# A change to a kernel

A Trainium2 kernel in raw Bass. Each change is traced through the code before it is run; then its result is given, and at the end why.

## The inputs

The reference program's inputs, by name, type and shape:

~~~text
L0_attn_a_x: float32 [8, 512, 512]
L0_attn_a_W_x: float32 [160, 512]
L0_attn_a_W_dt: float32 [512, 128]
L0_attn_a_b_dt: float32 [512]
L0_attn_a_A_log: float32 [512, 16]
L0_attn_a_D_param: float32 [512]
L0_attn_b_Wq: float32 [512, 512]
L0_attn_b_bq: float32 [512]
L0_attn_b_Wk: float32 [128, 512]
L0_attn_b_bk: float32 [128]
L0_attn_b_Wv: float32 [128, 512]
L0_attn_b_bv: float32 [128]
L0_attn_b_Wo: float32 [512, 512]
L0_attn_b_bo: float32 [512]
L0_ffn_gate_w: float32 [64, 512]
L0_ffn_w_gate: float32 [64, 512, 352]
L0_ffn_w_up: float32 [64, 512, 352]
L0_ffn_w_down: float32 [64, 352, 512]
L0_ffn_sw_gate: float32 [512, 704]
L0_ffn_sw_up: float32 [512, 704]
L0_ffn_sw_down: float32 [704, 512]
~~~

## The kernel

This version passes the check below. Parts that the changes do not touch are left out, as marked.

~~~python
from contextlib import ExitStack
import numpy as np
import concourse.bass as bass
from concourse import mybir
FP32 = mybir.dt.float32
BF16 = mybir.dt.bfloat16
I32 = mybir.dt.int32
ALU = mybir.AluOpType
ACT = mybir.ActivationFunctionType
AXIS_X = mybir.AxisListType.X
P = 128
BATCH, SEQ, H = 8, 512, 512
T = BATCH * SEQ
NT = T // P
QT = SEQ // P
HC = H // P
NSTATE, DT_RANK = 16, 128
HEADS, KV_HEADS, HEAD = 16, 4, 32
KV = KV_HEADS * HEAD
# ... lines 20 to 33 stand in the diff
NSTEP = BATCH * STEPS
HB = 4
SC = (SHARED + P - 1) // P
LAST_S = SHARED - (SC - 1) * P
OUT = 3
IC = 3
LAST_I = INTER - 2 * P
COLS = P * QT * (QT + 1) // 2
OFFSET = [P * t * (t + 1) // 2 for t in range(QT)]
# ... lines 43 to 49 stand in the diff
    def __init__(self, prog, name, keys, by=1, shared=False):
        self.shared = shared
        self.sem = prog.ctx.enter_context(prog.nc.semaphore(name))
        self.name, self.by, self.keys, self.sent = name, by, list(keys), 0
# ... lines 54 to 56 left out
    def up(self, *key):
        assert self.shared or self.keys[self.sent:self.sent + 1] == [key], (self.name, key, self.sent)
        self.sent += 1
        return self.sem, self.by
# ... lines 61 to 64 left out
        self.made = Signal(prog, name + "_made", products)
        self.taker = {k: e for k, e in takes}
        self.taken_by = {e: Signal(prog, f"{name}_taken_{e}", [k for k, by in takes if by == e])
                         for e in ("act", "dve")}
    def bank(self, *key):
        return self.banks[self.index[key] % len(self.banks)]
# ... lines 71 to 78 left out
    def wait_ge(self, signal, *key):
        value = signal.value[key]
        if self.past.get(signal.name, 0) < value:
            self.past[signal.name] = value
            self.engine.wait_ge(signal.sem, value)
    def wait_bank(self, ring, *key):
        before = ring.before(*key)
        if before is not None:
            self.wait_ge(ring.taken(*before), *before)
class Arena:
    def __init__(self, base):
        self.base, self.at = base, 0
    def cut(self, shape, dt=FP32):
        n = int(np.prod(shape))
        words = n if dt in (FP32, I32) else (n + 1) // 2
        words = (words + 7) // 8 * 8
        assert self.at + words <= ARENA, (self.at, words)
        view = self.base[:, self.at:self.at + words]
        self.at += words
        if dt != FP32:
            view = view.bitcast(dt)
        view = view[:, 0:n]
        if len(shape) == 2:
            view = view.rearrange("p (a b) -> p a b", a=shape[0])
        if len(shape) == 3:
            view = view.rearrange("p (a b c) -> p a b c", a=shape[0], b=shape[1])
        return view
def over(ap, axis, n):
    v = ap.unsqueeze(axis)
    shape = list(v.shape)
    shape[axis] = n
    return v.to_broadcast(shape)
# ... lines 111 to 157 left out
def scan_plan():
    plan = [("x_in", 0), ("scan_w",)]
    for step in prepare_steps(0):
        plan += step
    plan += [("x_in", 1), ("ff_w", 0), ("decay_w",), ("bc_in", 0), ("bc_in", 1)]
    coming, beside = iter(()), iter(())
# ... lines 164 to 208 left out
    done = [i for i in plan if i[0] in ("sg", "silu", "su", "hid", "fetch", "sd", "so")]
    return plan, done
def unit_list(m, done):
    begun = set(done)
    units = []
    for q in range(BATCH):
# ... lines 215 to 217 left out
            units.append([i for i in u if i not in begun])
        for t in range(QT):
# ... lines 220 to 226 stand in the diff
    plan += [("xt_in", m, q) for q in range(fronted, min(fronted + 2, BATCH))]
    if fronted == 0:
# ... lines 229 to 235 left out
    def spend(n):
        out = []
        while n > 0 and units and quad_of(units[-1]) in ready:
            out += units.pop()
            n -= 1
        return out
    def front(q):
        for step in front_steps(m, q):
# ... lines 244 to 248 left out
    if fronted == 0:
        fronts = fronts[1:]
        for step in front(0):
# ... lines 252 to 275 stand in the diff
    plan += [("xturn", m, 0), ("gather", m, nx)]
    left = len(units)
# ... lines 278 to 297 left out
    plan = [("xa_in", 0), ("attn_w",)]
# ... lines 299 to 312 left out
    for step in project(0):
# ... lines 314 to 316 left out
    coming = iter(())
# ... lines 318 to 339 left out
class Program:
    def __init__(self, nc, ctx, dram):
        self.nc, self.ctx, self.d = nc, ctx, dram
        self.signals = []
# ... lines 344 to 351 stand in the diff
            self.plan += stage + [("barrier", i)]
        self.memory(Arena(base))
        self.semaphores(stages)
    def memory(self, sb):
        self.ident, self.half = sb.cut([P]), sb.cut([8])
# ... lines 357 to 361 left out
        after = sb.at
        self.scan_memory(sb)
        sb.at = after
        self.ff_xnT[0][BATCH - 1] = sb.cut([HC, BANK])
        self.rest_memory(sb, 0)
        sb.at = start
        self.attention_memory(sb)
        sb.at = start
# ... lines 370 to 407 left out
    def rest_memory(self, sb, m):
        f = self.ff[m]
# ... lines 410 to 438 stand in the diff
        f["sg"], f["hid"] = sb.cut([INTER]), sb.cut([INTER])
        f["hT"] = [sb.cut([IC, PAIR]) for _ in range(2)]
# ... lines 441 to 460 left out
    def counter(self, name, *kinds, parts=None, by=1, where=None):
        keys = self.keys(*kinds, parts=parts)
        return Signal(self, name, [k for k in keys if where is None or where(*k)], by)
# ... lines 464 to 474 stand in the diff
        self.rings = []
# ... lines 476 to 504 left out
        self.x1_added = sig("x1_added", "x1", parts=range(QT))
# ... lines 506 to 509 left out
        self.y_copied = sig("y_copied", "xn_out", by=16, where=lambda m, q: q >= DIRECT[m])
        self.xt_in = [sig(f"xt_in{s}", "xt_in", by=16, where=lambda m, q, s=s: q % 2 == s) for s in range(2)]
        self.so_in = [sig(f"so_in{s}", "fetch", by=16,
                          where=lambda m, q, t, s=s: q < DIRECT[m] and (q * QT + t) % OUT == s) for s in range(OUT)]
        self.so_stored = [sig(f"so_out{s}", "so", by=16,
                              where=lambda m, q, t, s=s: q < DIRECT[m] and (q * QT + t) % OUT == s)
                          for s in range(OUT)]
        adds = [("so", *i[1:]) if i[0] == "so" else ("give", *i[1:]) for i in self.plan
                if i[0] == "give" or i[0] == "so" and i[2] >= DIRECT[i[1]]]
# ... lines 519 to 536 stand in the diff
        self.down_in = [sig(f"down_in{r}", "w_down", parts=range(2), by=16,
                            where=lambda m, e, i, r=r: e % RING_W[m] == r) for r in range(5)]
# ... lines 539 to 542 left out
        self.xa_in = [sig(f"xa_in{s}", "xa_in", by=16, where=lambda b, s=s: b % NXA == s) for s in range(NXA)]
# ... lines 544 to 555 left out
        _, m, q = n
# ... lines 557 to 572 left out
        mine = [k for k, in self.keys("apply") if self.norm(k)[1] is self.norm(n)[1]]
        i = mine.index(n)
        return mine[i - 1] if i else None
def tensor_engine(p, eng):
    nc, bank, PE = p.nc, p.bank, Queue(eng)
# ... lines 578 to 583 left out
        ring = p.ring_of(n)
        out, xn = bank[ring.bank("turn", n, c)], p.norm(n)[1]
# ... lines 586 to 594 left out
        ring, s = p.rings[0], b % 2
# ... lines 596 to 607 left out
        ring = p.rings[0]
# ... lines 609 to 615 left out
        first = g == 0 and c == 0
# ... lines 617 to 631 left out
        ring = p.ring_of(f)
        xnT, gw = p.ff_xnT[m][q], p.ff[m]["gw"]
        logits = bank[ring.bank("gate", m, q)][:, 0:QT * E].rearrange("p (t e) -> p t e", t=QT)
# ... lines 635 to 643 left out
        ring, f = p.ring_with("sg", m, q, j), p.ff[m]
# ... lines 645 to 668 left out
        ring, f, xnT = p.ring_with("su", m, q, j), p.ff[m], p.ff_xnT[m][q]
# ... lines 670 to 675 left out
    def shared_down(m, q, t):
        ring, f = p.ring_with("sd", m, q, t), p.ff[m]
        out = bank[ring.bank("sd", m, q, t)]
        PE.wait_bank(ring, "sd", m, q, t)
        up = p.ring_with("su", m, q, SC - 1)
        PE.wait_ge(up.taken_by["dve"], "su", m, q, SC - 1)
        for j in range(SC):
            rows = slice(0 if j < SC - 1 else P - LAST_S, P)
# ... lines 684 to 704 stand in the diff
        for c in range(HC):
            i = nc.tensor.transpose(out[:, c * PAIR:(c + 1) * PAIR], cols[:, c, :], p.ident)
        i.then_inc(*ring.made.up("xturn", m, k))
    def expert_up(m, k):
        ring, f, nw = p.rings[1 + 2 * m], p.ff[m], RING_W[m]
# ... lines 710 to 714 left out
        for w, made in ((0, p.gate_made), (1, p.up_made)):
# ... lines 716 to 732 left out
        ring, f, nw = p.rings[1 + 2 * m], p.ff[m], RING_W[m]
# ... lines 734 to 746 left out
        ring = p.rings[2]
# ... lines 748 to 756 left out
        ring = p.rings[2]
# ... lines 758 to 774 left out
        ring = p.rings[2]
# ... lines 776 to 786 left out
        ring, b = p.rings[2], n // REP
# ... lines 788 to 797 left out
    def attn_out(b, t):
        ring = p.rings[2]
# ... lines 800 to 802 left out
        for r in range(REP):
            i = nc.tensor.matmul(out[:, :], p.yT[:, r, t * P:(t + 1) * P], p.wo[:, r, :],
# ... lines 805 to 812 stand in the diff
            work[kind](*key)
def vector_engine(p, eng):
    nc, bank, V = p.nc, p.bank, Queue(eng)
# ... lines 816 to 821 left out
        x, _, (st, mv, _) = p.norm(n)
# ... lines 823 to 838 left out
        x, xn, (_, mv, rstd) = p.norm(n)
        before = p.norm_before(n)
# ... lines 841 to 882 left out
        ring, f = p.ring_with("su", m, q, j), p.ff[m]
# ... lines 884 to 893 left out
    def shared_out(m, q, t):
        ring, i = p.ring_with("sd", m, q, t), q * QT + t
        so, out = p.ff[m]["so"][i % OUT], bank[ring.bank("sd", m, q, t)]
# ... lines 897 to 901 left out
        else:
            wait_so_free(m, i)
            nc.vector.tensor_copy(so, out[:, :]).then_inc(*ring.taken_by["dve"].up("sd", m, q, t))
    def wait_so_free(m, i):
        if i >= OUT:
# ... lines 907 to 909 left out
            else:
# ... lines 911 to 937 stand in the diff
            i = nc.vector.max(out=f["top"][:, t, :], in_=score[:, t, 0:E])
        i.then_inc(*p.routed.up(m, q, "top"))
        V.wait_ge(p.routed, m, q, "top")
        nc.vector.tensor_copy(f["six"][:, :, 0:TOPK], f["top"][:, :, 0:TOPK]).then_inc(*p.routed.up(m, q, "six"))
        V.wait_ge(p.routed, m, q, "six")
        for t in range(QT):
            i = nc.vector.match_replace(out=marked[:, t, :], in_to_replace=f["six"][:, t, :],
# ... lines 945 to 1013 stand in the diff
        f = p.ff[m]
# ... lines 1015 to 1018 left out
        nc.vector.tensor_tensor(out=f["hid"], in0=f["sg"], in1=bank[2][:, 0:INTER],
                                op=ALU.mult).then_inc(*p.hidden.up(m, k))
# ... lines 1021 to 1023 left out
        ring = p.rings[2]
# ... lines 1025 to 1033 left out
        ring = p.rings[2]
# ... lines 1035 to 1053 left out
    def probs_flipped(n, c, j):
        if j != 1:
            return
        ring = p.rings[2]
# ... lines 1058 to 1060 left out
        first, width = TURNED_AT[1], (QT - 1) * P
# ... lines 1062 to 1064 left out
    def x3(b, t):
        ring, x = p.rings[2], p.xa[b % NXA]
        V.wait_ge(p.biased, b)
        V.wait_ge(ring.made, "wo", b, t)
        nc.vector.tensor_tensor(out=x[:, t, :], in0=x[:, t, :], in1=bank[ring.bank("wo", b, t)][:, :],
# ... lines 1070 to 1076 stand in the diff
        if kind in work:
            work[kind](*key)
def scalar_engine(p, eng):
    nc, bank, A = p.nc, p.bank, Queue(eng)
# ... lines 1081 to 1086 left out
        ring = p.ring_of(n)
# ... lines 1088 to 1097 left out
        ring, rows = p.rings[0], 2 * NSTATE
# ... lines 1099 to 1104 left out
        ring = p.rings[0]
# ... lines 1106 to 1110 left out
        ring, s = p.rings[0], b % 2
# ... lines 1112 to 1122 left out
        nc.scalar.activation(soft, soft, ACT.Exp, scale=-1.0).then_inc(*p.soft_exp.up(b, h))
# ... lines 1124 to 1126 left out
        nc.scalar.activation(soft, soft, ACT.Ln, bias=1.0).then_inc(*p.soft_ln.up(b, h))
# ... lines 1128 to 1141 left out
    def logit(m, q):
        f = p.ff[m]
# ... lines 1144 to 1150 stand in the diff
        ring, f = p.ring_with("sg", m, q, j), p.ff[m]
        n = P if j < SC - 1 else LAST_S
        A.wait_ge(ring.made, "sg", m, q, j)
        if (q, j) != (0, 0):
            before = ("su", m, q, j - 1) if j else ("su", m, q - 1, SC - 1)
            A.wait_ge(p.ring_with(*before).taken_by["dve"], *before)
# ... lines 1157 to 1165 stand in the diff
        if k > 0:
            A.wait_ge(p.hidden, m, k - 1)
        nc.scalar.activation(f["sg"], bank[1][:, 0:INTER], ACT.Silu).then_inc(*p.gated.up(m, k))
# ... lines 1169 to 1175 left out
    def give(m, k, half):
        ring, f, ny = p.rings[1 + 2 * m], p.ff[m], RING_Y[m]
        e, mine = 2 * k + half, slice(half * CAP, (half + 1) * CAP)
# ... lines 1179 to 1201 left out
        ring = p.rings[2]
# ... lines 1203 to 1205 left out
        first, width = TURNED_AT[FLIPS[j][0]], sum((QT - kb) * P for kb in FLIPS[j])
# ... lines 1207 to 1209 left out
        ring = p.rings[2]
# ... lines 1211 to 1222 left out
def pool_engine(p, eng):
    nc, G = p.nc, Queue(eng)
# ... lines 1225 to 1228 left out
        nc.gpsimd.affine_select(out=p.ident, in_=p.ident, compare_op=ALU.not_equal, fill=1.0, base=0,
                                pattern=[[-1, P]], channel_multiplier=1).then_inc(*p.consts_set.up(1))
# ... lines 1231 to 1238 left out
        _, _, (_, mv, out) = p.norm(n)
# ... lines 1240 to 1248 left out
    def feed(k):
        b, g, c = step_of(k)
        n = b * GROUPS + g
        G.wait_ge(p.dtx_ready, b, 1)
        G.wait_ge(p.b_in[n % 2], n)
        if k >= HB:
            G.wait_ge(p.y_summed, k - HB)
        nc.gpsimd.tensor_tensor(out=p.hb[k % HB], in0=over(p.dtx[b % 2][:, c, :], 1, NG), in1=p.bb[n % 2],
# ... lines 1257 to 1293 stand in the diff
            G.wait_ge(p.added, p.adds[i - 1])
        nc.gpsimd.indirect_dma_start(
            out=p.d["out" if m else "y"][:, :], out_offset=bass.IndirectOffsetOnAxis(ap=ids, axis=0), in_=rows,
            in_offset=None, bounds_check=T + CAP - 1, oob_is_err=True,
            compute_op=ALU.add).then_inc(*p.added.up(key))
    def shared_sum(m, q, t):
        if q < DIRECT[m]:
            return
        ring, i, f = p.ring_with("sd", m, q, t), q * QT + t, p.ff[m]
        G.wait_ge(ring.taken_by["dve"], "sd", m, q, t)
        G.wait_ge(p.y_copied, m, q)
# ... lines 1305 to 1313 stand in the diff
            mine = [k for k in p.so_stored[s].keys if k[0] == m]
            G.wait_ge(p.so_stored[s], *mine[-1])
# ... lines 1316 to 1322 stand in the diff
            oob_is_err=True).then_inc(*p.xe_in[s].up(m, k))
    def give(m, k, half):
        e, f = 2 * k + half, p.ff[m]
        if half:
            G.wait_ge(p.rings[1 + 2 * m].taken_by["act"], "down", m, k)
        else:
            G.wait_ge(p.scaled, m, k, half)
# ... lines 1330 to 1333 left out
        nc.gpsimd.affine_select(out=p.amask[:, SEQ - P:], in_=p.amask[:, SEQ - P:], compare_op=ALU.is_ge, fill=NEG,
                                base=0, pattern=[[-1, P]], channel_multiplier=1).then_inc(*p.amask_set.up(1))
    def bias(b):
# ... lines 1337 to 1339 left out
        nc.gpsimd.tensor_tensor(out=x, in0=x, in1=over(p.bo, 1, QT), op=ALU.add).then_inc(*p.biased.up(b))
    def divide(k):
        n, t = k // QT, QT - 1 - k % QT
        width = (t + 1) * P
        own = p.pr[n % 2][:, :, OFFSET[t]:OFFSET[t] + width]
        G.wait_ge(p.inverted, k)
# ... lines 1346 to 1352 stand in the diff
            work[kind](*key)
def sync_engine(p, eng):
    nc, d, SP = p.nc, p.d, Queue(eng)
# ... lines 1356 to 1362 stand in the diff
        return view[:, b * QT:(b + 1) * QT, :]
    def constants():
        SP.wait_ge(p.consts_set, 1)
    def barrier(i):
# ... lines 1367 to 1380 left out
        if i == 2:
            for b in range(BATCH - NXA, BATCH):
                SP.wait_ge(p.x3_stored[b % NXA], b, QT - 1)
        eng.drain().then_inc(*p.stage_done.up(i, 4))
        SP.wait_ge(p.stage_done, i, 4)
    def x_in(b):
        s = b % 2
        if b >= 2:
# ... lines 1389 to 1394 stand in the diff
        nc.sync.dma_start(p.wdt, d["wdtT"]).then_inc(*p.scan_w.up(1))
# ... lines 1396 to 1419 left out
    def x1(b):
        SP.wait_ge(p.x1_added, b, QT - 1)
        nc.sync.dma_start(tokens(x1_v, b), p.xin[b % 2]).then_inc(*p.x1_stored[b % 2].up(b))
# ... lines 1423 to 1429 stand in the diff
    def fetch(m, q, t):
        if q >= DIRECT[m]:
# ... lines 1432 to 1443 left out
        ring, i = p.ring_with("sd", m, q, t), q * QT + t
# ... lines 1445 to 1447 left out
    def xt_in(m, q):
        s = q % 2
        if q >= 2 and (m, q - 2) in p.xt_in[s].value:
            SP.wait_ge(p.normed, ("F", m, q - 2))
            if q - 2 >= DIRECT[m]:
                SP.wait_ge(p.y_copied, m, q - 2)
# ... lines 1454 to 1463 stand in the diff
        if e >= nw:
            SP.wait_ge(p.up_made, m, (e - nw) // 2)
# ... lines 1466 to 1468 left out
    def w_down(m, e):
# ... lines 1470 to 1472 left out
        if e >= nw:
            SP.wait_ge(p.rings[1 + 2 * m].made, "down", m, (e - nw) // 2)
# ... lines 1475 to 1494 stand in the diff
        nc.sync.dma_start(p.xa[b % NXA], tokens(y_v[0], b)).then_inc(*p.xa_in[b % NXA].up(b))
# ... lines 1496 to 1506 left out
    def x3(b, t):
        if t == QT - 1:
            SP.wait_ge(p.rings[2].taken_by["dve"], "wo", b, t)
# ... lines 1510 to 1516 stand in the diff
            work[kind](*key)
def build(nc, dram):
    with ExitStack() as ctx:
# ... lines 1520 to 1522 left out
        def _(eng):
            tensor_engine(p, eng)
        @block.vector
        def _(eng):
# ... lines 1527 to 1540 left out
    inv = f(10000.0) ** (f(-2.0) * np.arange(HEAD // 2, dtype=f) / f(HEAD))
# ... lines 1542 to 1544 left out
def lay_out(inputs):
# ... lines 1546 to 1548 left out
    return {
# ... lines 1550 to 1558 left out
        "w_gate": c(g["L0_ffn_w_gate"]), "w_up": c(g["L0_ffn_w_up"]), "w_down": c(g["L0_ffn_w_down"]),
        "sw_gate": c(g["L0_ffn_sw_gate"]), "sw_up": c(g["L0_ffn_sw_up"]), "sw_down": c(g["L0_ffn_sw_down"]),
# ... lines 1561 to 1567 stand in the diff
        dram[n] = nc.dram_tensor(f"scratch_{n}", shape, FP32).ap()
# ... lines 1569 to 1578 left out
~~~

## The check

Each version is built for the chip and then run in the instruction-level simulator with its race detector on. The run must end, and the outputs must be finite and agree with the reference within bounds. A version can fail by a data race, a semaphore race, a deadlock, NaN or inf, wrong values, a read of memory that it has not written, or a refusal by the build. The simulator fills memory that was never written with NaN and refuses most reads of bytes that still belong to an earlier tile.

## Change 1, to the kernel above

~~~diff
--- before.py
+++ after.py
@@ -20,14 +20,17 @@
 REP = HEADS // KV_HEADS
 E, TOPK, INTER, CAP = 64, 6, 352, 64
 SHARED = 2 * INTER
-SLOTS = E * CAP
 PAIR = 2 * CAP
 NPAIR = E // 2
+ROW = H + E
+PICKS = CAP // 8
+LAST_PICK = 2 * PICKS - 2
+NQP = BATCH // 2
 EPS = 1e-5
 NEG = -1e30
 SCALE = float(1.0 / np.sqrt(np.float32(HEAD)))
 BANK = 512
-ARENA = 52800
+ARENA = 52928
 NG = 2
 GROUPS = NSTATE // NG
 STEPS = GROUPS * HC
@@ -43,7 +46,7 @@
 TURNED_AT = [sum((QT - i) * P for i in range(j)) for j in range(QT)]
 FLIPS = ((0,), (1,), (2, 3))
 NXA, NSC = 3, 6
-DIRECT = (8, 4)
+DIRECT = (6, 5)
 RING_W, RING_X, RING_Y = (5, 4), (3, 2), (4, 2)
 BESIDE_SCAN = 7
 class Signal:
@@ -220,7 +223,7 @@
             u = [("fetch", m, q, t + 1)] * (t < QT - 1) + [("sd", m, q, t), ("so", m, q, t)]
             units.append([i for i in u if i not in begun])
     return [u for u in units if any(i[0] in ("silu", "hid", "so") for i in u)]
-def rest_plan(m, fronted, done, early, front_at):
+def rest_plan(m, fronted, done, early):
     nw, nx = RING_W[m], RING_X[m]
     ahead = nw - 2
     plan = [("route_w", m)]
@@ -252,24 +255,20 @@
             plan += step
     for q in range(BATCH):
         coming = list(front(fronts[q])) if q < len(fronts) else []
-        cut = [coming[:3], coming[3:]] if coming else []
-        if q == 0 or not coming:
-            pass
-        for step in range(4):
-            plan += [(f"route{step}", m, q)]
-            if cut and step in front_at:
-                for s in cut.pop(0):
-                    plan += s
-            plan += spend(early[step])
-        for part in cut:
-            for s in part:
-                plan += s
+        plan += [("route0", m, q)]
+        for step in coming[:3]:
+            plan += step
+        plan += spend(early[0])
+        plan += [("route1", m, q)]
+        for step in coming[3:]:
+            plan += step
+        plan += spend(early[1])
+        if q % 2:
+            plan += [("fold", m, q // 2)] + spend(early[2])
         if q == 1:
             plan += [i for e in range(ahead) for i in (("w_up", m, e), ("w_down", m, e))]
-    plan += [("table", m)]
-    plan += spend(2)
-    plan += [("lists", m)]
-    plan += spend(2)
+    plan += [("merge", m)] + spend(2)
+    plan += [("lists", m)] + spend(2)
     plan += [("turnover", m)]
     plan += [("gather", m, p) for p in range(nx)]
     plan += [i for e in range(ahead, nw) for i in (("w_up", m, e), ("w_down", m, e))]
@@ -344,8 +343,8 @@
         base = ctx.enter_context(nc.sbuf_tensor("arena", [P, ARENA], FP32))
         self.bank = [ctx.enter_context(nc.psum_tensor(f"bank{i}", [P, BANK], FP32)) for i in range(8)]
         scan, done = scan_plan()
-        first = rest_plan(0, BESIDE_SCAN, done, (1, 0, 1, 1), (1, 3))
-        second = rest_plan(1, 0, [], (1, 1, 1, 2), (1, 2))
+        first = rest_plan(0, BESIDE_SCAN, done, (1, 0, 1))
+        second = rest_plan(1, 0, [], (3, 3, 1))
         stages = [scan, first, attention_plan(), second]
         self.plan = [("constants",)]
         for i, stage in enumerate(stages):
@@ -410,29 +409,23 @@
         f["tok2"] = sb.cut([NPAIR], I32)
         f["wts"] = sb.cut([NPAIR])
         f["tok1"] = sb.cut([E], I32)
-        f["xe"] = [sb.cut([H]) for _ in range(RING_X[m])]
+        f["xe"] = [sb.cut([ROW]) for _ in range(RING_X[m])]
         f["ye"] = [f["spare"]] + [sb.cut([H]) for _ in range(RING_Y[m] - 1)]
         def weights():
             return sb.cut([HC, INTER]), sb.cut([HC, INTER]), sb.cut([IC, H])
         f["ring"] = [weights() for _ in range(RING_W[m] - 2)]
         region = sb.at
-        f["tri"], f["ones"] = sb.cut([P], BF16), sb.cut([P], BF16)
-        f["trif"] = sb.cut([P])
-        f["token"] = sb.cut([NT])
-        f["first"] = sb.cut([E])
-        f["pad"] = sb.cut([E, 2])
         f["xt"] = [sb.cut([QT, H]) for _ in range(2)]
         f["xn"] = sb.cut([QT, H])
-        f["score"], f["marked"] = sb.cut([QT, E + 2]), sb.cut([QT, E + 2])
-        f["mask"], f["seen"] = sb.cut([QT, E], BF16), sb.cut([E], BF16)
-        f["small"] = sb.cut([3, QT])
-        f["top"], f["six"], f["best"] = (sb.cut([QT, 8]) for _ in range(3))
-        f["valid"], f["code"] = sb.cut([QT, E]), sb.cut([QT, E])
-        f["where"] = [sb.cut([QT, 8], I32) for _ in range(2)]
-        f["equal"] = sb.cut([QT * TOPK, E])
-        f["pair"] = [sb.cut([QT, TOPK, 2]) for _ in range(2)]
-        f["tab2"], f["tab1"] = sb.cut([NPAIR, 2]), sb.cut([E, 2])
-        f["zero"] = sb.cut([H])
+        f["score"] = [sb.cut([QT, E + 2]) for _ in range(2)]
+        f["marked"] = sb.cut([QT, E + 2])
+        f["mask"] = [sb.cut([QT, E]) for _ in range(2)]
+        f["less"], f["sum"], f["inv"] = (sb.cut([QT]) for _ in range(3))
+        f["top"], f["six"] = (sb.cut([QT, 8]) for _ in range(2))
+        f["rank"], f["code"], f["list"] = (sb.cut([SEQ]) for _ in range(3))
+        f["slot"], f["empty"], f["tok"] = (sb.cut([CAP]) for _ in range(3))
+        f["count"] = sb.cut([CAP])
+        f["zero"] = sb.cut([ROW])
         sb.at = region
         f["ring"] += [weights() for _ in range(2)]
         f["xeT"] = [sb.cut([HC, PAIR]) for _ in range(2)]
@@ -464,11 +457,12 @@
     def semaphores(self, stages):
         sig = self.counter
         made_by = {"turn": "turn", "bc": "bc", "dtr": "dtr", "dt": "dt", "gate": "gate", "sg": "sg", "su": "su",
-                   "sd": "sd", "route2": "pos", "xturn": "xturn", "down": "down", "proj": "proj",
+                   "sd": "sd", "fold": "fold", "merge": "merge", "lists": "lists", "xturn": "xturn", "down": "down", "proj": "proj",
                    "values": "values", "pflip": "pflip", "weigh": "weigh", "wo": "wo"}
         taken_by = {"turned": ("turn", "act"), "bc_out": ("bc", "act"), "dtr_out": ("dtr", "act"),
                     "dt_out": ("dt", "act"), "logit": ("gate", "act"), "silu": ("sg", "act"), "hid": ("su", "dve"),
-                    "so": ("sd", "dve"), "route2": ("pos", "dve"), "xturn": ("xturn", "dve"),
+                    "so": ("sd", "dve"), "fold": ("fold", "dve"), "merge": ("merge", "dve"), "lists": ("lists", "dve"),
+                    "xturn": ("xturn", "dve"),
                     "projected": ("proj", "dve"), "valued": ("values", "dve"), "weigh": ("weigh", "act"),
                     "wo": ("wo", "dve")}
         banks = ([4, 5, 6, 7], [0, 4, 5, 6, 7], [4, 5, 6, 7], [0, 4, 5, 6, 7])
@@ -519,18 +513,15 @@
         self.add_order = {k: i for i, k in enumerate(adds)}
         self.adds = adds
         self.added = Signal(self, "rows_added", [(k,) for k in adds], 16)
-        self.route_set = sig("route_set", "route_w", parts=range(3))
-        self.padded = sig("table_padded", "pads", by=16)
+        self.route_set = sig("route_set", "route_w", parts=range(2))
         self.pads_out = sig("pads_out", "pads", parts=range(2), by=16)
-        steps = ("max", "less", "sum", "inv", "score", "top", "six", "marked", "mask", "code", "valid",
-                 "seen0", "seen1", "seen2", "seen3", "coded", "best", "where", "equal", "picked", "pair")
+        steps = ("max", "less", "inv", "score", "top", "six", "marked", "mask")
         self.routed = Signal(self, "routed", [(m, q, s) for m, q in self.keys("route0") for s in steps])
         self.score_exp = sig("score_exp", "route0")
-        self.scattered = [sig(f"scattered{s}", "route3", parts=range(QT * TOPK), by=16,
-                              where=lambda m, q, i, s=s: q % 2 == s) for s in range(2)]
-        self.table_in = sig("table_in", "table", parts=range(2), by=16)
-        self.listed = sig("listed", "lists")
-        self.flip_bank = sig("flip_bank", "table")
+        self.score_out = [sig(f"score_out{s}", "route1", by=16, where=lambda m, q, s=s: q % 2 == s) for s in range(2)]
+        self.picked = sig("picked", "fold", "merge", parts=range(LAST_PICK + 1))
+        self.slotted = sig("slotted", "merge", parts=range(2))
+        self.flip_bank = sig("flip_bank", "lists")
         self.xe_in = [sig(f"xe_in{s}", "gather", by=16, where=lambda m, p, s=s: p % RING_X[m] == s) for s in range(3)]
         self.up_in = [sig(f"up_in{r}", "w_up", parts=range(2), by=16,
                           where=lambda m, e, i, r=r: e % RING_W[m] == r) for r in range(5)]
@@ -684,21 +675,35 @@
             i = nc.tensor.matmul(out[:, :], f["shT"][rows, j, t * P:(t + 1) * P], f["swd"][rows, j, :],
                                  start=j == 0, stop=j == SC - 1)
         i.then_inc(*ring.made.up("sd", m, q, t))
-    def positions(m, q):
+    def fold(m, i):
         ring, f = p.rings[1 + 2 * m], p.ff[m]
-        PE.wait_ge(p.route_set, m, 2)
-        PE.wait_ge(p.routed, m, q, "mask")
-        PE.wait_bank(ring, "pos", m, q)
-        pos = bank[ring.bank("pos", m, q)][:, 0:QT * E].rearrange("p (t e) -> p t e", t=QT)
-        for t in range(QT):
-            nc.tensor.matmul(pos[:, t, :], f["tri"], f["mask"][:, t, :], start=True, stop=False)
-            for before in range(t):
-                nc.tensor.matmul(pos[:, t, :], f["ones"], f["mask"][:, before, :], start=False, stop=False)
-            i = nc.tensor.matmul(pos[:, t, :], f["ones"], f["seen"], start=False, stop=True)
-        i.then_inc(*ring.made.up("pos", m, q))
+        out = bank[ring.bank("fold", m, i)]
+        PE.wait_bank(ring, "fold", m, i)
+        PE.wait_ge(p.routed, m, 2 * i + 1, "mask")
+        for h in range(2):
+            for t in range(QT):
+                x = nc.tensor.matmul(out[h * E:(h + 1) * E, t * P:(t + 1) * P], f["mask"][h][:, t, :], p.ident,
+                                     start=True, stop=True)
+        x.then_inc(*ring.made.up("fold", m, i))
+    def merge(m):
+        ring, f = p.rings[1 + 2 * m], p.ff[m]
+        PE.wait_bank(ring, "merge", m)
+        PE.wait_ge(p.picked, m, NQP - 1, LAST_PICK)
+        nc.tensor.matmul(bank[ring.bank("merge", m)][0:E, 0:NQP * CAP], p.ident[:, E:2 * E], f["list"][:, 0:NQP * CAP],
+                         start=True, stop=True).then_inc(*ring.made.up("merge", m))
+    def lists(m):
+        ring, f = p.rings[1 + 2 * m], p.ff[m]
+        out, tok = bank[ring.bank("lists", m)], f["tok"][0:E, :]
+        PE.wait_bank(ring, "lists", m)
+        PE.wait_ge(p.slotted, m, 1)
+        nc.tensor.matmul(out[0:CAP, 0:E], tok, p.ident[0:E, 0:E], start=True, stop=True)
+        for h in range(2):
+            i = nc.tensor.matmul(out[h * CAP:(h + 1) * CAP, E:E + NPAIR], tok, p.ident[0:E, h:E:2],
+                                 start=True, stop=True)
+        i.then_inc(*ring.made.up("lists", m))
     def x_turn(m, k):
         ring, f, s = p.rings[1 + 2 * m], p.ff[m], k % RING_X[m]
-        cols = f["xe"][s].rearrange("p (m c) -> p c m", c=HC)
+        cols = f["xe"][s][:, 0:H].rearrange("p (m c) -> p c m", c=HC)
         out = bank[ring.bank("xturn", m, k)]
         PE.wait_bank(ring, "xturn", m, k)
         PE.wait_ge(p.xe_in[s], m, k)
@@ -805,8 +810,8 @@
                                  start=r == 0, stop=r == REP - 1)
         i.then_inc(*ring.made.up("wo", b, t))
     work = {"constants": constants, "barrier": barrier, "turn": turn, "bc": bc, "dtr": dtr, "dt": dt, "sum": y_sum,
-            "gate": gate, "sg": shared_gate, "su": shared_up, "sd": shared_down, "route2": positions,
-            "xturn": x_turn, "up": expert_up, "flip": flip, "down": expert_down, "proj": attn_project,
+            "gate": gate, "sg": shared_gate, "su": shared_up, "sd": shared_down, "fold": fold, "merge": merge,
+            "lists": lists, "xturn": x_turn, "up": expert_up, "flip": flip, "down": expert_down, "proj": attn_project,
             "values": attn_values, "score": score, "pflip": probs_flip, "weigh": weigh, "wo": attn_out}
     for kind, *key in p.plan:
         if kind in work:
@@ -911,27 +916,21 @@
                 V.wait_ge(p.added, ("so", m, q, t))
     def route0(m, q):
         f = p.ff[m]
-        logits, small = f["logits"][q % len(f["logits"])], f["small"]
-        own = f["score"][:, :, 0:E]
         ring = p.ring_of(("F", m, q))
-        V.wait_ge(p.route_set, m, 2)
+        V.wait_ge(p.route_set, m, 1)
         V.wait_ge(ring.taken_by["act"], "gate", m, q)
-        nc.vector.tensor_reduce(out=small[:, 0, :], in_=logits, axis=AXIS_X,
+        nc.vector.tensor_reduce(out=f["less"], in_=f["logits"][q % len(f["logits"])], axis=AXIS_X,
                                 op=ALU.max).then_inc(*p.routed.up(m, q, "max"))
         V.wait_ge(p.routed, m, q, "max")
-        nc.vector.tensor_tensor(out=own, in0=logits, in1=over(small[:, 0, :], 2, E),
-                                op=ALU.subtract).then_inc(*p.routed.up(m, q, "less"))
+        nc.vector.tensor_scalar(f["less"], f["less"], -1.0, None, ALU.mult).then_inc(*p.routed.up(m, q, "less"))
     def route1(m, q):
-        f = p.ff[m]
-        score, small, marked = f["score"], f["small"], f["marked"]
+        f, s = p.ff[m], q % 2
+        score, marked = f["score"][s], f["marked"]
         own = score[:, :, 0:E]
         V.wait_ge(p.score_exp, m, q)
-        nc.vector.tensor_reduce(out=small[:, 1, :], in_=own, axis=AXIS_X,
-                                op=ALU.add).then_inc(*p.routed.up(m, q, "sum"))
-        V.wait_ge(p.routed, m, q, "sum")
-        nc.vector.reciprocal(small[:, 2, :], small[:, 1, :]).then_inc(*p.routed.up(m, q, "inv"))
+        nc.vector.reciprocal(f["inv"], f["sum"]).then_inc(*p.routed.up(m, q, "inv"))
         V.wait_ge(p.routed, m, q, "inv")
-        nc.vector.tensor_tensor(out=own, in0=own, in1=over(small[:, 2, :], 2, E),
+        nc.vector.tensor_tensor(out=own, in0=own, in1=over(f["inv"], 2, E),
                                 op=ALU.mult).then_inc(*p.routed.up(m, q, "score"))
         V.wait_ge(p.routed, m, q, "score")
         for t in range(QT):
@@ -945,69 +944,58 @@
                                         in_values=score[:, t, :], imm_value=-2.0)
         i.then_inc(*p.routed.up(m, q, "marked"))
         V.wait_ge(p.routed, m, q, "marked")
-        nc.vector.tensor_scalar(f["mask"], marked[:, :, 0:E], -2.0, None,
+        if q >= 2:
+            V.wait_ge(p.rings[1 + 2 * m].made, "fold", m, (q - 2) // 2)
+        nc.vector.tensor_scalar(f["mask"][s], marked[:, :, 0:E], -2.0, None,
                                 ALU.is_equal).then_inc(*p.routed.up(m, q, "mask"))
-    def route2(m, q):
+    def pick(key, code, out):
+        for r in range(PICKS):
+            eight = out[:, r * 8:(r + 1) * 8]
+            nc.vector.max(out=eight, in_=code).then_inc(*p.picked.up(*key, 2 * r))
+            if r < PICKS - 1:
+                V.wait_ge(p.picked, *key, 2 * r)
+                nc.vector.match_replace(out=code, in_to_replace=eight, in_values=code,
+                                        imm_value=0.0).then_inc(*p.picked.up(*key, 2 * r + 1))
+                V.wait_ge(p.picked, *key, 2 * r + 1)
+    def fold(m, i):
         ring, f = p.rings[1 + 2 * m], p.ff[m]
-        valid, code, mask, seen = f["valid"], f["code"], f["mask"], f["seen"]
-        pos = bank[ring.bank("pos", m, q)][:, 0:QT * E].rearrange("p (t e) -> p t e", t=QT)
-        V.wait_ge(ring.made, "pos", m, q)
-        nc.vector.tensor_scalar(valid, pos, float(CAP), None, ALU.is_lt).then_inc(*p.routed.up(m, q, "code"))
-        nc.vector.tensor_scalar(code, pos, -1.0, None,
-                                ALU.mult).then_inc(*ring.taken_by["dve"].up("pos", m, q))
-        V.wait_ge(p.routed, m, q, "code")
-        V.wait_ge(ring.taken_by["dve"], "pos", m, q)
-        nc.vector.tensor_tensor(out=valid, in0=valid, in1=mask, op=ALU.mult)
-        nc.vector.tensor_tensor(out=code, in0=code, in1=over(f["first"], 1, QT),
-                                op=ALU.add).then_inc(*p.routed.up(m, q, "valid"))
-        for t in range(QT):
-            nc.vector.tensor_tensor(out=seen, in0=seen, in1=mask[:, t, :],
-                                    op=ALU.add).then_inc(*p.routed.up(m, q, f"seen{t}"))
-            V.wait_ge(p.routed, m, q, f"seen{t}")
-        nc.vector.tensor_tensor(out=code, in0=code, in1=valid, op=ALU.mult).then_inc(*p.routed.up(m, q, "coded"))
-        V.wait_ge(p.routed, m, q, "coded")
-        for t in range(QT):
-            i = nc.vector.max(out=f["best"][:, t, :], in_=code[:, t, :])
-        i.then_inc(*p.routed.up(m, q, "best"))
-    def route3(m, q):
-        f, s = p.ff[m], q % 2
-        code, best, equal, score, pair = f["code"], f["best"], f["equal"], f["score"], f["pair"][s]
-        V.wait_ge(p.routed, m, q, "best")
-        if q >= 2:
-            V.wait_ge(p.scattered[s], m, q - 2, QT * TOPK - 1)
-        nc.vector.tensor_scalar(f["where"][s], best, -1.0, float(SLOTS), ALU.mult,
-                                ALU.add).then_inc(*p.routed.up(m, q, "where"))
-        for t in range(QT):
-            i = nc.vector.tensor_tensor(out=equal[:, t * TOPK:(t + 1) * TOPK, :], in0=over(code[:, t, :], 1, TOPK),
-                                        in1=over(best[:, t, 0:TOPK], 2, E), op=ALU.is_equal)
-        i.then_inc(*p.routed.up(m, q, "equal"))
-        V.wait_ge(p.routed, m, q, "equal")
-        for t in range(QT):
-            i = nc.vector.tensor_tensor(out=equal[:, t * TOPK:(t + 1) * TOPK, :],
-                                        in0=equal[:, t * TOPK:(t + 1) * TOPK, :],
-                                        in1=over(score[:, t, 0:E], 1, TOPK), op=ALU.mult)
-        i.then_inc(*p.routed.up(m, q, "picked"))
-        V.wait_ge(p.routed, m, q, "picked")
-        nc.vector.tensor_reduce(out=pair.rearrange("p t k w -> p (t k) w")[:, :, 1], in_=equal, axis=AXIS_X,
-                                op=ALU.add)
-        nc.vector.tensor_copy(pair[:, :, :, 0],
-                              over(f["token"][:, q * QT:(q + 1) * QT], 2,
-                                   TOPK)).then_inc(*p.routed.up(m, q, "pair"))
-    def table(m):
+        V.wait_ge(ring.made, "fold", m, i)
+        nc.vector.scalar_tensor_tensor(out=f["code"], in0=f["rank"], scalar=float(-2 * SEQ * i),
+                                       in1=bank[ring.bank("fold", m, i)][:, :], op0=ALU.add,
+                                       op1=ALU.mult).then_inc(*ring.taken_by["dve"].up("fold", m, i))
+        V.wait_ge(ring.taken_by["dve"], "fold", m, i)
+        pick((m, i), f["code"], f["list"][:, i * CAP:(i + 1) * CAP])
+    def merge(m):
+        ring, f = p.rings[1 + 2 * m], p.ff[m]
+        V.wait_ge(ring.made, "merge", m)
+        nc.vector.tensor_copy(f["list"][0:E, NQP * CAP:], bank[ring.bank("merge", m)][0:E, 0:NQP * CAP]).then_inc(
+            *ring.taken_by["dve"].up("merge", m))
+        V.wait_ge(ring.taken_by["dve"], "merge", m)
+        slot, empty, tok = f["slot"][0:E, :], f["empty"][0:E, :], f["tok"][0:E, :]
+        pick((m,), f["list"][0:E, :], slot)
+        V.wait_ge(p.picked, m, LAST_PICK)
+        nc.vector.scalar_tensor_tensor(out=empty, in0=slot, scalar=0.0, in1=f["count"][0:E, :], op0=ALU.is_equal,
+                                       op1=ALU.mult).then_inc(*p.slotted.up(m, 0))
+        V.wait_ge(p.slotted, m, 0)
+        nc.vector.tensor_tensor(out=tok, in0=empty, in1=slot, op=ALU.subtract).then_inc(*p.slotted.up(m, 1))
+    def lists(m):
+        ring, f = p.rings[1 + 2 * m], p.ff[m]
+        out = bank[ring.bank("lists", m)]
         nc.vector.memset(bank[3][LAST_I:P, :], 0.0).then_inc(*p.flip_bank.up(m))
-    def lists(m):
-        f = p.ff[m]
-        V.wait_ge(p.table_in, m, 1)
-        nc.vector.tensor_copy(f["tok2"], f["tab2"][:, :, 0])
-        nc.vector.tensor_copy(f["wts"], f["tab2"][:, :, 1])
-        nc.vector.tensor_copy(f["tok1"][0:CAP, :], f["tab1"][0:CAP, :, 0]).then_inc(*p.listed.up(m))
+        V.wait_ge(ring.made, "lists", m)
+        nc.vector.tensor_scalar(f["tok2"], out[:, E:E + NPAIR], float(T), None, ALU.add)
+        nc.vector.tensor_scalar(f["tok1"][0:CAP, :], out[0:CAP, 0:E], float(T), None,
+                                ALU.add).then_inc(*ring.taken_by["dve"].up("lists", m))
     def x_turned(m, k):
         ring, f = p.rings[1 + 2 * m], p.ff[m]
         V.wait_ge(ring.made, "xturn", m, k)
         if k < 2:
-            V.wait_ge(p.listed, m)
+            V.wait_ge(p.rings[1 + 2 * m].taken_by["dve"], "lists", m)
         else:
             V.wait_ge(p.up_made, m, k - 2)
+        for h in range(2):
+            mine, e = slice(h * CAP, (h + 1) * CAP), H + 2 * k + h
+            nc.vector.tensor_copy(f["wts"][mine, k:k + 1], f["xe"][k % RING_X[m]][mine, e:e + 1])
         nc.vector.tensor_copy(f["xeT"][k % 2], bank[ring.bank("xturn", m, k)][:, :].rearrange(
             "p (c t) -> p c t", c=HC)).then_inc(*ring.taken_by["dve"].up("xturn", m, k))
     def expert_hidden(m, k):
@@ -1070,7 +1058,7 @@
                                 op=ALU.add).then_inc(*ring.taken_by["dve"].up("wo", b, t))
     work = {"constants": constants, "barrier": barrier, "stats": stats, "apply": apply, "decay_w": decay_w,
             "dt_sum": dt_sum, "scan": scan, "sum": y_weigh, "x1": x1, "hid": hidden, "so": shared_out,
-            "route0": route0, "route1": route1, "route2": route2, "route3": route3, "table": table, "lists": lists,
+            "route0": route0, "route1": route1, "fold": fold, "merge": merge, "lists": lists,
             "xturn": x_turned, "up": expert_hidden, "attn_w": attn_w, "projected": projected, "valued": valued,
             "score": masked, "divide": divide, "pflip": probs_flipped, "wo": x3}
     for kind, *key in p.plan:
@@ -1144,7 +1132,7 @@
         ring, n = p.ring_of(("F", m, q)), len(f["logits"])
         A.wait_ge(ring.made, "gate", m, q)
         if q >= n:
-            A.wait_ge(p.routed, m, q - n, "less")
+            A.wait_ge(p.score_exp, m, q - n)
         logits = bank[ring.bank("gate", m, q)][:, 0:QT * E].rearrange("p (t e) -> p t e", t=QT)
         nc.scalar.copy(f["logits"][q % n], logits).then_inc(*ring.taken_by["act"].up("gate", m, q))
     def silu(m, q, j):
@@ -1157,9 +1145,14 @@
         nc.scalar.activation(f["ssg"][P - n:, :], bank[ring.bank("sg", m, q, j)][0:n, :],
                              ACT.Silu).then_inc(*ring.taken_by["act"].up("sg", m, q, j))
     def route0(m, q):
-        own = p.ff[m]["score"][:, :, 0:E]
+        f, s = p.ff[m], q % 2
         A.wait_ge(p.routed, m, q, "less")
-        nc.scalar.activation(own, own, ACT.Exp).then_inc(*p.score_exp.up(m, q))
+        if q >= 2:
+            A.wait_ge(p.score_out[s], m, q - 2)
+        for t in range(QT):
+            i = nc.scalar.activation(f["score"][s][:, t, 0:E], f["logits"][q % len(f["logits"])][:, t, :], ACT.Exp,
+                                     bias=f["less"][:, t:t + 1], accum_out=f["sum"][:, t:t + 1])
+        i.then_inc(*p.score_exp.up(m, q))
     def expert_gate(m, k):
         f = p.ff[m]
         A.wait_ge(p.gate_made, m, k)
@@ -1257,37 +1250,19 @@
                                 op=ALU.mult).then_inc(*p.fed.up(k))
     def route_w(m):
         f = p.ff[m]
-        nc.gpsimd.memset(f["ones"], 1.0)
-        nc.gpsimd.memset(f["seen"], 0.0)
+        for tile in f["score"]:
+            nc.gpsimd.memset(tile, -1.0)
         nc.gpsimd.memset(f["six"], -1.0)
-        nc.gpsimd.memset(f["score"], -1.0)
-        nc.gpsimd.memset(f["pad"], 0.0)
         nc.gpsimd.memset(f["zero"], 0.0)
         nc.gpsimd.iota(f["ids"], pattern=[[P, NT]], base=0, channel_multiplier=1)
-        nc.gpsimd.iota(f["token"], pattern=[[P, NT]], base=0, channel_multiplier=1,
+        nc.gpsimd.iota(f["count"], pattern=[[1, CAP]], base=0, channel_multiplier=0,
                        allow_small_or_imprecise_dtypes=True)
-        nc.gpsimd.iota(f["first"], pattern=[[-CAP, E]], base=SLOTS, channel_multiplier=0,
-                       allow_small_or_imprecise_dtypes=True)
-        nc.gpsimd.memset(f["trif"], 1.0).then_inc(*p.route_set.up(m, 0))
+        nc.gpsimd.iota(f["rank"], pattern=[[-1, SEQ]], base=T, channel_multiplier=0,
+                       allow_small_or_imprecise_dtypes=True).then_inc(*p.route_set.up(m, 0))
         G.wait_ge(p.route_set, m, 0)
-        nc.gpsimd.iota(f["pad"][:, :, 0], pattern=[[0, E]], base=T, channel_multiplier=1,
-                       allow_small_or_imprecise_dtypes=True)
-        nc.gpsimd.affine_select(out=f["trif"], in_=f["trif"], compare_op=ALU.is_gt, fill=0.0, base=0,
-                                pattern=[[1, P]], channel_multiplier=-1).then_inc(*p.route_set.up(m, 1))
+        nc.gpsimd.iota(f["rank"][E:2 * E, :], pattern=[[-1, SEQ]], base=T - SEQ, channel_multiplier=0,
+                       allow_small_or_imprecise_dtypes=True).then_inc(*p.route_set.up(m, 1))
         G.wait_ge(p.route_set, m, 1)
-        nc.gpsimd.tensor_copy(f["tri"], f["trif"]).then_inc(*p.route_set.up(m, 2))
-        G.wait_ge(p.route_set, m, 2)
-    def scatter(m, q):
-        f, s = p.ff[m], q % 2
-        G.wait_ge(p.padded, m)
-        G.wait_ge(p.routed, m, q, "pair")
-        for t in range(QT):
-            for k in range(TOPK):
-                nc.gpsimd.indirect_dma_start(
-                    out=p.d["tab"][:, :],
-                    out_offset=bass.IndirectOffsetOnAxis(ap=f["where"][s][:, t, k:k + 1], axis=0),
-                    in_=f["pair"][s][:, t, k, :], in_offset=None, bounds_check=SLOTS - 1,
-                    oob_is_err=False).then_inc(*p.scattered[s].up(m, q, t * TOPK + k))
     def add_rows(key, m, rows, ids):
         i = p.add_order[key]
         if i > 0:
@@ -1305,9 +1280,11 @@
         add_rows(("so", m, q, t), m, f["so"][i % OUT], f["ids"][:, i:i + 1])
     def turnover(m):
         f = p.ff[m]
-        G.wait_ge(p.listed, m)
+        G.wait_ge(p.rings[1 + 2 * m].taken_by["dve"], "lists", m)
         G.wait_ge(p.pads_out, m, 1)
         G.wait_ge(p.xn_out, m, BATCH - 1)
+        for s in range(2):
+            G.wait_ge(p.score_out[s], m, BATCH - 2 + s)
         if DIRECT[m] < BATCH:
             G.wait_ge(p.y_copied, m, BATCH - 1)
         for s in range(OUT):
@@ -1316,7 +1293,7 @@
     def gather(m, k):
         f, s = p.ff[m], k % RING_X[m]
         if k >= RING_X[m]:
-            G.wait_ge(p.rings[1 + 2 * m].made, "xturn", m, k - RING_X[m])
+            G.wait_ge(p.rings[1 + 2 * m].taken_by["dve"], "xturn", m, k - RING_X[m])
         nc.gpsimd.indirect_dma_start(
             out=f["xe"][s], out_offset=None, in_=p.d["xn"][:, :],
             in_offset=bass.IndirectOffsetOnAxis(ap=f["tok2"][:, k:k + 1], axis=0), bounds_check=T + CAP - 1,
@@ -1346,7 +1323,7 @@
         nc.gpsimd.tensor_tensor(out=own, in0=own, in1=over(p.rden[:, k % 2, :], 2, width),
                                 op=ALU.mult).then_inc(*p.divided.up(k))
     work = {"constants": constants, "barrier": barrier, "rstd": rstd, "dtx": dtx, "scan": feed, "route_w": route_w,
-            "route3": scatter, "so": shared_sum, "turnover": turnover, "gather": gather, "give": give,
+            "so": shared_sum, "turnover": turnover, "gather": gather, "give": give,
             "attn_w": attn_w, "bias": bias, "divide": divide}
     for kind, *key in p.plan:
         if kind in work:
@@ -1356,7 +1333,8 @@
     x_v = d["x"].rearrange("(n p) h -> p n h", p=P)
     x1_v = d["x1"].rearrange("(n p) h -> p n h", p=P)
     x3_v = d["x3"].rearrange("(n p) h -> p n h", p=P)
-    xn_v = d["xn"][0:T, :].rearrange("(n p) h -> p n h", p=P)
+    xn_v = d["xn"][0:T, 0:H].rearrange("(n p) h -> p n h", p=P)
+    score_v = d["xn"][0:T, H:].rearrange("(n p) e -> p n e", p=P)
     y_v = [d[n][0:T, :].rearrange("(n p) h -> p n h", p=P) for n in ("y", "out")]
     before = [x1_v, x3_v]
     def tokens(view, b):
@@ -1389,6 +1367,8 @@
             SP.wait_ge(p.x1_stored[s], b - 2)
             if b - 2 < BESIDE_SCAN:
                 SP.wait_ge(p.normed, ("F", 0, b - 2))
+                if b - 2 >= DIRECT[0]:
+                    SP.wait_ge(p.y_copied, 0, b - 2)
         nc.sync.dma_start(p.xin[s], tokens(x_v, b)).then_inc(*p.x_in[s].up(b))
     def scan_w():
         nc.sync.dma_start(p.wx, d["wxT"].rearrange("(c p) k -> p c k", p=P)).then_inc(*p.scan_w.up(0))
@@ -1423,7 +1403,10 @@
     def xn_out(m, q):
         x, xn, _ = p.norm(("F", m, q))
         if q >= DIRECT[m]:
-            SP.wait_ge(p.xt_in[q % 2], m, q)
+            if m == 0 and q < BESIDE_SCAN:
+                SP.wait_ge(p.x1_added, q, QT - 1)
+            else:
+                SP.wait_ge(p.xt_in[q % 2], m, q)
             nc.sync.dma_start(tokens(y_v[m], q), x).then_inc(*p.y_copied.up(m, q))
         SP.wait_ge(p.normed, ("F", m, q))
         nc.sync.dma_start(tokens(xn_v, q), xn).then_inc(*p.xn_out.up(m, q))
@@ -1454,10 +1437,9 @@
         nc.sync.dma_start(p.ff[m]["xt"][s], tokens(before[m], q)).then_inc(*p.xt_in[s].up(m, q))
     def pads(m):
         f = p.ff[m]
-        SP.wait_ge(p.route_set, m, 2)
-        nc.sync.dma_start(d["tab"].rearrange("(e c) t -> c e t", c=CAP), f["pad"][0:CAP]).then_inc(*p.padded.up(m))
+        SP.wait_ge(p.route_set, m, 1)
         nc.sync.dma_start(d["xn"][T:T + CAP, :], f["zero"][0:CAP, :]).then_inc(*p.pads_out.up(m, 0))
-        nc.sync.dma_start(d["out" if m else "y"][T:T + CAP, :], f["zero"][0:CAP, :]).then_inc(*p.pads_out.up(m, 1))
+        nc.sync.dma_start(d["out" if m else "y"][T:T + CAP, :], f["zero"][0:CAP, 0:H]).then_inc(*p.pads_out.up(m, 1))
     def w_up(m, e):
         f, nw = p.ff[m], RING_W[m]
         r = e % nw
@@ -1475,20 +1457,17 @@
         nc.sync.dma_start(dn[:, 0:2, :], d["w_down"][e, 0:2 * P, :].rearrange("(j p) h -> p j h", p=P)).then_inc(
             *p.down_in[r].up(m, e, 0))
         nc.sync.dma_start(dn[0:LAST_I, 2, :], d["w_down"][e, 2 * P:, :]).then_inc(*p.down_in[r].up(m, e, 1))
-    def table(m):
-        f = p.ff[m]
-        for q in (BATCH - 2, BATCH - 1):
-            SP.wait_ge(p.scattered[q % 2], m, q, QT * TOPK - 1)
-        nc.sync.dma_start(f["tab2"], d["tab"].rearrange("(q c) t -> c q t", c=PAIR)).then_inc(*p.table_in.up(m, 0))
-        nc.sync.dma_start(f["tab1"][0:CAP], d["tab"].rearrange("(e c) t -> c e t", c=CAP)).then_inc(
-            *p.table_in.up(m, 1))
+    def route1(m, q):
+        SP.wait_ge(p.routed, m, q, "score")
+        nc.sync.dma_start(tokens(score_v, q), p.ff[m]["score"][q % 2][:, :, 0:E]).then_inc(*p.score_out[q % 2].up(m, q))
     def turnover(m):
-        SP.wait_ge(p.listed, m)
+        SP.wait_ge(p.rings[1 + 2 * m].taken_by["dve"], "lists", m)
         SP.wait_ge(p.pads_out, m, 1)
         SP.wait_ge(p.xn_out, m, BATCH - 1)
+        for s in range(2):
+            SP.wait_ge(p.score_out[s], m, BATCH - 2 + s)
         if DIRECT[m] < BATCH:
             SP.wait_ge(p.y_copied, m, BATCH - 1)
-        SP.wait_ge(p.rings[1 + 2 * m].made, "pos", m, BATCH - 1)
     def xa_in(b):
         if b >= NXA:
             SP.wait_ge(p.x3_stored[b % NXA], b - NXA, QT - 1)
@@ -1510,7 +1489,7 @@
             nc.sync.dma_start(tokens(x3_v, b), p.xa[b % NXA]).then_inc(*p.x3_stored[b % NXA].up(b, t))
     work = {"constants": constants, "barrier": barrier, "x_in": x_in, "scan_w": scan_w, "ff_w": ff_w,
             "bc_out": bc_out, "bc_in": bc_in, "x1": x1, "xn_out": xn_out, "fetch": fetch, "so": so, "xt_in": xt_in,
-            "pads": pads, "w_up": w_up, "w_down": w_down, "table": table, "turnover": turnover, "xa_in": xa_in,
+            "pads": pads, "w_up": w_up, "w_down": w_down, "route1": route1, "turnover": turnover, "xa_in": xa_in,
             "attn_w": attn_w, "wo": x3}
     for kind, *key in p.plan:
         if kind in work:
@@ -1561,7 +1540,7 @@
         "rope": rope_factor(),
     }
 SCRATCH = {"bc": (BATCH, 2 * NSTATE, SEQ), "x1": (T, H), "x3": (T, H),
-           "y": (T + CAP, H), "xn": (T + CAP, H), "tab": (SLOTS, 2)}
+           "y": (T + CAP, H), "xn": (T + CAP, ROW)}
 def declare(nc, arrays):
     dram = {n: nc.dram_tensor(f"in_{n}", a.shape, FP32, kind="ExternalInput").ap() for n, a in arrays.items()}
     for n, shape in SCRATCH.items():
~~~

### Trace

1. The diff in order.
- Constants: `SLOTS` goes; `ROW`=576, `PICKS`=8, `LAST_PICK`=14, `NQP`=4; `ARENA` +128 words; `DIRECT` (8,4) to (6,5).
- `rest_plan`: four route steps become `route0`, `route1`, a `fold` per odd q, then `merge`, `lists`; spend counts change.
- Memory: `xe` rows 576 wide, `score` and `mask` doubled, `code` cut anew as `[SEQ]`, new `rank`, `list`, `slot`, `tok`, `count`.
- Semaphores: rings gain fold/merge/lists; new `score_out`, `picked`, `slotted`; scatter and table signals go.
- PE: fold, merge, lists. DVE: route, pick, and a `wts` copy in `x_turned`. ACT: exp with bias and sum, new logits wait. Pool: route_w, scatter removed, gather wait. SP: score store, y copy from `xin`, turnover waits.

2. Are tokens encoded correctly? `rank` is 4096-s on rows 0..63 and 3584-s on rows 64..127; the second iota follows `G.wait_ge(p.route_set, m, 0)`. Fold i subtracts 1024i. Batch 0, s=0 gives 4096; batch 7 (i=3, h=1), s=511 gives 3584-511-3072=1. So the code is T minus token, never 0 for a chosen token. `mask[h]` belongs to q=2i+h, matching `s = q % 2`. All 128x512 words of the fold bank are written by eight `start=True` matmuls, none accumulating.

3. The pick counts: r=0..7 increments parts 0,1,...,13,14, which is 15 = `LAST_PICK + 1`, in key order. Merge uses (m, part) keys and fold (m, i, part), so they do not collide. In-place replacement and the next max are separated by waits. Repeated zeros are replaced by 0.0 and stay zeros.

4. Merge: `ident[:, E:2*E]` selects list rows 64..127 into PSUM rows 0..63, columns 0..255, all written by four folds of 64. They are copied to list columns 256..511. Slot holds the 64 largest codes, hence the first 64 tokens. An empty slot j gives tok=j, a used one -code; adding T gives T+j or the token. Pad rows stay distinct within one add, which the Trainium skill's DMA page requires of scatter indices. The maximum T+63 meets `bounds_check=T + CAP - 1`.

5. Lists: K=64, M=64; `out[c,e]=tok[e,c]`; the halves use `ident[0:E, h:E:2]`, 32 columns, giving expert 2k+h. Columns 0..95 fit the bank. DVE reads rows 0..127 only in columns 64..95, and both halves are written there. No operand joins two PSUM inputs.

6. Could ACT wait on itself? `A.wait_ge(p.score_exp, m, q - n)` is now an ACT increment. For m=0, seven fronts precede any route0. Under the old wait, n below 7 would already have needed DVE's route0 from the next stage during the scan. Front 7 lies in loop 0 after `route0`, so n=7 or more is safe. For m=1 front(q+1) follows route0(q), so even n=1 waits on an earlier item. No cycle follows.

7. Score tile reuse: at q=2 ACT waits `score_out[0]` for q=0, and "less" of q=2 follows DVE's "marked" of q=0. `less` is rewritten only after DVE waited `score_exp` of the prior q. `sum` is read by the reciprocal before the next "less". `mask[0]` at q=2 waits fold 0, an earlier plan item. SP's route1 waits on "score" of the same q, which DVE makes in the same item without waiting for SP's part. All close.

8. Weights: `wts` column k comes from `xe` columns 512+2k+h, gathered from `score_v`. Does the gather wait for the stores? Pool turnover waits both `score_out` signals at q=6,7 and `xn_out` 7. The pad rows are zeroed over 576 columns. Reuse of `xe[s]` now waits DVE's `taken_by` for xturn, whose instruction follows the two copies in DVE's strict FIFO. Closed.

9. Region reuse: SP writes weight rings after "lists" taken, score stores, xn stores, pads and y copies. PE's last region read, `tok`, precedes "lists" made. DVE's `xeT` write follows the gather, itself behind Pool's turnover. Closed.

10. Is every direct unit spent before turnover, which waits its store? The visible structure suggests about 6+4=10 units per q (unit construction is left out). For m=1: 8*6+4+4=56 against 5*10=50. For m=0: 8+4+4=16; the old plan spent at most 28 and needed 80, so about 52 were done in the scan; 52+16=68 against 60. Would the scan reach "so" at q=6, with `ids` unwritten? At 52 it would not, though the exact count is hidden.

11. The y copy of q=6, m=0 reads `xin[0]` after `x1_added`. `x_in` needs its new wait only for b=8, which does not exist. Is this copy complete before stage 1 reuses scan memory? The barrier lines for i=0 are left out; no printed wait on `y_copied` lies there. The SP drain is not stated by the Trainium skill to cover DMAs, and one queue does not order completions. An unseen wait may cover it; this stays open.

12. Space: 52928*4=211712 bytes against about 208 KiB (about 212,800), so the arena fits. `xe` adds 192 words for m=0 and 128 for m=1; the layout total cannot be formed. Arithmetic on integers to 4096 in fp32 is exact, and the exp bias and sum are [P,1] operands.

13. The routing computation, indices and waits close. The riskiest access is the q=6 copy out of `xin[0]`, ordered for its data by `SP.wait_ge(p.x1_added, q, QT - 1)` but with its end at barrier 0 resting on unseen lines. No printed line shows a certain failure, so a pass is forecast, with a data race as the main alternative.

Verdict before the run: it passes the check (chance of passing: 64 in 100).

### Result

The version passed the check. It also gave the right result on a Trainium2 chip.

## Why change 1 passed

A near version was refused by the build:

~~~text
AssertionError: matmul output partition dimension mismatch: expected 144 (lhsT free dimension), but got 128
  line 1493, in build: @block.tensor
  line 1495, in _: tensor_engine(p, eng)
  line 818, in tensor_engine: work[kind](*key)
  line 711, in x_turn: i = nc.tensor.transpose(out[:, c * PAIR:(c + 1) * PAIR], cols[:, c, :], p.ident)
~~~

From that version to this one (the hunks that bear on the fault; 12 others are left out):

~~~diff
--- before.py
+++ after.py
@@ -704,5 +704,5 @@
     def x_turn(m, k):
         ring, f, s = p.rings[1 + 2 * m], p.ff[m], k % RING_X[m]
-        cols = f["xe"][s].rearrange("p (m c) -> p c m", c=HC)
+        cols = f["xe"][s][:, 0:H].rearrange("p (m c) -> p c m", c=HC)
         out = bank[ring.bank("xturn", m, k)]
         PE.wait_bank(ring, "xturn", m, k)
@@ -1430,7 +1438,7 @@
     def pads(m):
         f = p.ff[m]
-        SP.wait_ge(p.route_set, m)
+        SP.wait_ge(p.route_set, m, 1)
         nc.sync.dma_start(d["xn"][T:T + CAP, :], f["zero"][0:CAP, :]).then_inc(*p.pads_out.up(m, 0))
-        nc.sync.dma_start(d["out" if m else "y"][T:T + CAP, :], f["zero"][0:CAP, :]).then_inc(*p.pads_out.up(m, 1))
+        nc.sync.dma_start(d["out" if m else "y"][T:T + CAP, :], f["zero"][0:CAP, 0:H]).then_inc(*p.pads_out.up(m, 1))
     def w_up(m, e):
         f, nw = p.ff[m], RING_W[m]
~~~

The easiest place to break is the widening of `f["xe"]` from `H` to `ROW = H + E`, that is 512 to 576 words, because `x_turn` splits that row over `HC` = 4. The line that keeps it right is `cols = f["xe"][s][:, 0:H].rearrange("p (m c) -> p c m", c=HC)`: 512/4 = 128, so `cols[:, c, :]` is 128 by 128 and fits `out[:, c * PAIR:(c + 1) * PAIR]` with its 128 partitions.

The near version lacked `[:, 0:H]`. There 576/4 = 144, and the message says "expected 144 (lhsT free dimension), but got 128". The rule comes from that message: a matmul's output partitions must equal the free size of its stationary operand. A cut also keeps the score columns out of the expert input; they are read only by the `f["wts"]` copies.

The same growth meets a second narrow place, the pad store to `y` or `out`, whose rows are `H` wide. Here it reads `f["zero"][0:CAP, 0:H]`; the near version's uncut form was not run past the first refusal.

For data order, the weight copies sit behind `V.wait_ge(ring.made, "xturn", m, k)`, and the gather reuses `xe` only after `taken_by["dve"]` of "xturn".

The trace in hindsight. No step of it fails. The pass rests on steps 2 to 9, which close the codes, picks, lists, weights and reuse. Step 8 handles order and columns of the widened `xe`, and step 12 its size, but no step tests the 128-wide split in `x_turn` or the `0:H` cut in `pads`, the places where the near version differs in shape, so the trace closes the risks only in part. Step 10 used an assumed 10 units per batch and step 11 left barrier 0 open, both on left-out lines. The passing run and the right result on the chip settle step 11's doubt for this version: no race was reported on the copy out of `xin[0]`. They also show that turnover was reached, as step 10 expected.

To carry over. When a change widens a tile's row to carry extra columns, recompute every `rearrange`, transpose and DMA that took the whole row, and check that each is cut back to the old width or matches the new one.
